# Loop peeling and wait clean-up in the attention pipeline and the expert phase of a hand-synchronised MoE layer kernel

A Trainium2 kernel in raw Bass, reviewed for correctness before it was run.

## The reference

~~~python
import numpy as np
import jax
import jax.numpy as jnp
def _softmax(x, axis=-1):
    return jax.nn.softmax(x, axis=axis)
def _gelu(x):
    return jax.nn.gelu(x, approximate=True)
def _silu(x):
    return jax.nn.silu(x)
def _sigmoid(x):
    return jax.nn.sigmoid(x)
def _layernorm(x, axis=-1, eps=1e-05):
    m = jnp.mean(x, axis=axis, keepdims=True)
    v = jnp.var(x, axis=axis, keepdims=True)
    return (x - m) / jnp.sqrt(v + eps)
def _scatter_add(tgt, idx, src, axis=0):
    return tgt.at[idx].add(src)
def _segment_sum(src, seg, n):
    return jax.ops.segment_sum(src, seg, n)
kernel_name = 'mk_seq_preln_d1_jaxref_r8_724a04'
def setup_inputs(seed: int=0):
    np.random.seed(seed)
    _w = jnp.asarray
    def _L0_attn_setup():
        import jax, jax.numpy as jnp
        import numpy as np
        B, S, D, H = (4, 1024, 128, 16)
        HD = D // H
        def elu_feature_map(x):
            return jax.nn.elu(x) + 1.0
        key = jax.random.key(seed)
        k1, k2, k3 = jax.random.split(key, 3)
        x = jax.random.normal(k1, (B, S, D), dtype=jnp.float32)
        w_qkv = jax.random.normal(k2, (3 * D, D), dtype=jnp.float32) * D ** (-0.5)
        w_out = jax.random.normal(k3, (D, D), dtype=jnp.float32) * D ** (-0.5)
        return {'x': x, 'w_qkv': w_qkv, 'w_out': w_out}
    _L0_attn_in = _L0_attn_setup()
    def _L0_ffn_setup():
        import jax, jax.numpy as jnp
        import numpy as np
        import math
        B, S, H, I, E = (4, 256, 128, 512, 8)
        TOP_K = 2
        CAPACITY_FACTOR = 1.25
        key = jax.random.key(seed)
        k1, k2, k3, k4, k5 = jax.random.split(key, 5)
        x = jax.random.normal(k1, (B, S, H), dtype=jnp.float32)
        W_router = jax.random.normal(k2, (E, H), dtype=jnp.float32) * (1.0 / math.sqrt(H))
        b_router = jnp.zeros((E,), dtype=jnp.float32)
        experts_inter = jax.random.normal(k3, (E, H, I), dtype=jnp.float32) * 0.02
        experts_out = jax.random.normal(k4, (E, I, H), dtype=jnp.float32) * 0.02
        return {'x': x, 'W_router': W_router, 'b_router': b_router, 'experts_inter': experts_inter, 'experts_out': experts_out}
    _L0_ffn_in = _L0_ffn_setup()
    _d = {'L0_attn_x': _L0_attn_in['x'], 'L0_attn_w_qkv': _L0_attn_in['w_qkv'], 'L0_attn_w_out': _L0_attn_in['w_out'], 'L0_ffn_W_router': _L0_ffn_in['W_router'], 'L0_ffn_b_router': _L0_ffn_in['b_router'], 'L0_ffn_experts_inter': _L0_ffn_in['experts_inter'], 'L0_ffn_experts_out': _L0_ffn_in['experts_out']}
    _x0 = _d['L0_attn_x']
    _d['L0_attn_x'] = jax.random.normal(jax.random.fold_in(jax.random.key(seed), 1), (8, 1024, 128), dtype=_x0.dtype)
    del _x0
    return _d
def reference(L0_attn_x, L0_attn_w_qkv, L0_attn_w_out, L0_ffn_W_router, L0_ffn_b_router, L0_ffn_experts_inter, L0_ffn_experts_out):
    def _L0_attn_ref(x, w_qkv, w_out):
        import jax, jax.numpy as jnp
        import numpy as np
        B, S, D, H = (4, 1024, 128, 16)
        HD = D // H
        def elu_feature_map(x):
            return jax.nn.elu(x) + 1.0
        Bv, Sv, Dv = x.shape
        qkv = (x @ w_qkv.T).reshape(Bv, Sv, 3, H, HD)
        qkv = jnp.transpose(qkv, (2, 0, 3, 1, 4))
        q, k, v = (qkv[0], qkv[1], qkv[2])
        q = elu_feature_map(q)
        k = elu_feature_map(k)
        kv = jnp.einsum('bhsd,bhse->bhde', k, v)
        out = jnp.einsum('bhsd,bhde->bhse', q, kv)
        k_sum = k.sum(axis=2)
        normalizer = jnp.einsum('bhsd,bhd->bhs', q, k_sum)[..., None]
        normalizer = jnp.maximum(normalizer, 1e-06)
        out = (out / normalizer).transpose(0, 2, 1, 3).reshape(Bv, Sv, Dv)
        return out @ w_out.T
    def _L0_ffn_ref(x, W_router, b_router, experts_inter, experts_out):
        import jax, jax.numpy as jnp
        import numpy as np
        import math
        B, S, H, I, E = (4, 256, 128, 512, 8)
        TOP_K = 2
        CAPACITY_FACTOR = 1.25
        b, s, h = x.shape
        e = experts_inter.shape[0]
        T = b * s
        capacity = math.ceil(T / e * CAPACITY_FACTOR)
        x_flat = x.reshape(T, h)
        logits = x_flat @ W_router.T + b_router
        weights_flat = jax.nn.softmax(logits, axis=-1)
        top_vals, top_idx = jax.lax.top_k(weights_flat, TOP_K)
        topk_flat = jnp.zeros_like(weights_flat).at[jnp.arange(T)[:, None], top_idx].set(top_vals)
        routing_mask = (topk_flat > 0).astype(jnp.int32)
        order = jnp.argsort(-routing_mask, axis=0, stable=True)
        sorted_mask = jnp.take_along_axis(routing_mask, order, axis=0)
        sorted_mask = sorted_mask[:capacity]
        sorted_idx = order[:capacity]
        used_tokens = (sorted_idx * sorted_mask).reshape(-1)
        mask_flat = sorted_mask.reshape(-1).astype(x.dtype)
        inputs_tokens = x_flat[used_tokens] * mask_flat[:, None]
        inputs_tokens = inputs_tokens.reshape(capacity, e, h)
        inputs_weights = jnp.take_along_axis(topk_flat, sorted_idx, axis=0)
        hmid = jnp.einsum('ceh,ehi->cei', inputs_tokens, experts_inter)
        hmid = jax.nn.relu(hmid)
        out = jnp.einsum('cei,eih->ceh', hmid, experts_out)
        out = out * inputs_weights[:, :, None]
        combined = jnp.zeros((T, h), dtype=x.dtype).at[used_tokens].add(out.reshape(-1, h))
        return combined.reshape(b, s, h)
    x = L0_attn_x
    x = x + _L0_attn_ref(_layernorm(x, axis=-1), L0_attn_w_qkv, L0_attn_w_out)
    x = x + _L0_ffn_ref(_layernorm(x, axis=-1), L0_ffn_W_router, L0_ffn_b_router, L0_ffn_experts_inter, L0_ffn_experts_out)
    return x
_drawn_inputs = setup_inputs
def setup_inputs(seed=0):
    import zlib
    import numpy as np
    out = dict(_drawn_inputs(seed))
    spreads = {'L0_ffn_b_router': (0.0, 0.8)}
    factors = {'L0_ffn_experts_inter': 2.682}
    for name, (base, spread) in spreads.items():
        noise = np.random.default_rng([zlib.crc32(name.encode()), seed]).standard_normal(out[name].shape)
        drawn = base * np.exp(spread * noise) if base else spread * noise
        out[name] = jnp.asarray(drawn.astype(out[name].dtype))
    for name, factor in factors.items():
        out[name] = (out[name] * factor).astype(out[name].dtype)
    return out
~~~

## The kernel before

This version passed the check below.

~~~python
from contextlib import ExitStack
import concourse.bass as bass
from concourse import mybir
F32 = mybir.dt.float32
BF16 = mybir.dt.bfloat16
I32 = mybir.dt.int32
ALU = mybir.AluOpType
ACT = mybir.ActivationFunctionType
AX = mybir.AxisListType
P = 128
HEADS = 16
TOP = 2
LN_EPS = 1e-5
NORM_MIN = 1e-6
ON_QUEUE = 16
FAR = 16384.0
NO_LOGIT = -3.0e38
class Seq:
    def __init__(self, n, parity, half):
        self.n, self.u, self.half = n, parity, half
    @staticmethod
    def fixed(n):
        return Seq(n, n % 2, n // 2)
    def shift(self, k):
        if isinstance(self.n, int):
            return Seq.fixed(self.n + k)
        v = self.u + k
        return Seq(self.n + k, v % 2, self.half + v // 2)
def wait(eng, sem, value, most=None):
    if isinstance(value, int):
        if most is not None:
            value = min(value, most)
        if value <= 0:
            return
    eng.wait_ge(sem, value)
class Chain:
    def __init__(self, eng, sem, per):
        self.eng, self.sem, self.per = eng, sem, per
    def begin(self, b):
        self.base, self.j = b.n * self.per, 0
    def link(self, ins):
        self.j += 1
        assert self.j <= self.per
        ins.then_inc(self.sem, 1)
        self.eng.wait_ge(self.sem, self.base + self.j)
    def end(self):
        assert self.j == self.per, (self.j, self.per)
def moe_layer(nc, x, w_qkv, w_out, w_router, b_router, w_inter, w_exp_out, out):
    NB, S, D = x.shape
    E, _, I = w_inter.shape
    TILES = S // P
    CH = 2
    TC = TILES // CH
    HD = D // HEADS
    CAP = -(-NB * S * 5 // (E * 4))
    ET = CAP // P
    PAIR = 2
    NCH = ET // PAIR
    IB = I // P
    PAY = D + E + 1
    ON = D + HEADS
    assert D == P and CAP % P == 0 and ET % PAIR == 0 and TC * P == 512
    x_v = x.rearrange("b (p t) d -> b p (t d)", p=P)
    out_v = out.rearrange("b (p t) d -> b p (t d)", p=P)
    out_rows = out.rearrange("b s d -> (b s) d")
    places = nc.dram_tensor("places", [E * CAP, PAY], F32).ap()
    places_v = places.rearrange("(e p t) c -> e p (t c)", e=E, p=P)
    w2_v = w_exp_out.rearrange("e (c p) h -> e p c h", p=P)
    with ExitStack() as ctx:
        def sb(name, shape, dt=F32):
            return ctx.enter_context(nc.sbuf_tensor(name, shape, dt))
        def sem(name):
            return ctx.enter_context(nc.semaphore(name))
        bank = [ctx.enter_context(nc.psum_tensor(f"bank{i}", [P, 512], F32)) for i in range(8)]
        ident = sb("ident", [P, P])
        ident_bf = sb("ident_bf", [P, P], BF16)
        before = sb("before", [P, P], BF16)
        ones_bf = sb("ones_bf", [P, P], BF16)
        head_mask = sb("head_mask", [P, HEADS, HD])
        head_sel = sb("head_sel", [P, HEADS])
        first_e = sb("first_e", [P, TILES, E])
        base_e = sb("base_e", [P, TILES, E])
        bias_e = sb("bias_e", [P, E])
        w_raw = sb("w_raw", [P, 4, P])
        wr_raw = sb("wr_raw", [E, P])
        w_t = sb("w_t", [P, 4, P])
        wr_t = sb("wr_t", [P, E])
        empty = sb("empty", [P, ET, PAY])
        xs = sb("xs", [P, NB, TILES, D])
        st1 = sb("st1", [P, TILES, 6])
        st2 = sb("st2", [P, TILES, 6])
        ln1 = sb("ln1", [P, 10, TILES])
        ln2 = sb("ln2", [P, 10, TILES])
        xn = sb("xn", [P, TILES, D + 1])
        xt = sb("xt", [P, CH, 512])
        kx = sb("kx", [P, CH, 512])
        qx = sb("qx", [P, CH, 512])
        phik = sb("phik", [P, CH, 512])
        phiqt = sb("phiqt", [P, CH, 512])
        g_sb = sb("g_sb", [P, D + 1])
        gt_sb = sb("gt_sb", [P, D])
        kvn = sb("kvn", [P, ON])
        nrm = sb("nrm", [P, CH, TC * HEADS])
        rnrm = sb("rnrm", [P, CH, TC * HEADS])
        on = sb("on", [P, CH, 512])
        ot = sb("ot", [P, CH, 512])
        x1 = sb("x1", [P, TILES, D])
        pay = sb("pay", [P, 2, TILES, PAY])
        x1t = sb("x1t", [P, CH, 512])
        rt = sb("rt", [P, 16, TILES, E])
        rm = sb("rm", [P, 8, TILES])
        mask_bf = sb("mask_bf", [P, TILES, E], BF16)
        seen = sb("seen", [P, E], F32)
        seen_bf = sb("seen_bf", [P, E], BF16)
        choice = sb("choice", [P, TOP, TILES])
        spot = sb("spot", [P, 2, TOP, TILES], I32)
        rows = sb("rows", [P, 2, ET, PAY])
        w1 = sb("w1", [P, 2, I])
        w2 = sb("w2", [P, 2, IB, D])
        rt_t = sb("rt_t", [P, 2, PAIR * P])
        hid = sb("hid", [P, 2, IB, PAIR * P])
        yo = sb("yo", [P, 2, ET, D])
        w_in, wr_in = sem("w_in"), sem("wr_in")
        x_in = [sem(f"x_in{u}") for u in range(2)]
        const_z, const_done, payload_ids = sem("const_z"), sem("const_done"), sem("payload_ids")
        empty_set, empty_stored = sem("empty_set"), sem("empty_stored")
        ones_set = sem("ones_set")
        w_turned, w_kept = sem("w_turned"), sem("w_kept")
        n_chain, var1, ln1_log, root1, xn_ready = (sem(s) for s in ("n_chain", "var1", "ln1_log", "root1", "xn_ready"))
        x_turned = [sem(f"x_turned{c}") for c in range(CH)]
        xt_ready = [sem(f"xt_ready{c}") for c in range(CH)]
        k_made, q_made = sem("k_made"), sem("q_made")
        k_relu, q_relu, k_exp, q_exp = (sem(s) for s in ("k_relu", "q_relu", "k_exp", "q_exp"))
        phik_ready, phiq_ready = sem("phik_ready"), sem("phiq_ready")
        g_half, g_made, g_kept, g_turned, gt_kept, kv_made, kvn_ready = (
            sem(s) for s in ("g_half", "g_made", "g_kept", "g_turned", "gt_kept", "kv_made", "kvn_ready"))
        o_made, o_chain, o_ready = sem("o_made"), sem("o_chain"), sem("o_ready")
        o_turned = [sem(f"o_turned{c}") for c in range(CH)]
        ot_ready = [sem(f"ot_ready{c}") for c in range(CH)]
        y_made, x1_ready, x1_stored = sem("y_made"), sem("x1_ready"), sem("x1_stored")
        b_chain, var2, ln2_log, root2, ln2_ready, pay_x = (
            sem(s) for s in ("b_chain", "var2", "ln2_log", "root2", "ln2_ready", "pay_x"))
        x1_turned = [sem(f"x1_turned{c}") for c in range(CH)]
        x1t_ready = [sem(f"x1t_ready{c}") for c in range(CH)]
        logits_made, logits_kept, c_chain, shifted, exps, mask_ready = (
            sem(s) for s in ("logits_made", "logits_kept", "c_chain", "shifted", "exps", "mask_ready"))
        pool_going = sem("pool_going")
        pos_made, spots_ready = sem("pos_made"), sem("spots_ready")
        sent = [sem(f"sent{u}") for u in range(2)]
        rows_in = [sem(f"rows_in{u}") for u in range(2)]
        w1_in = [sem(f"w1_in{u}") for u in range(2)]
        w2_in = [sem(f"w2_in{u}") for u in range(2)]
        r_turned, rt_ready, h_made, h_act, h_dve, e_made, yo_ready = (
            sem(s) for s in ("r_turned", "rt_ready", "h_made", "h_act", "h_dve", "e_made", "yo_ready"))
        added = [sem(f"added{u}") for u in range(2)]
        b_t0, b_t1, b_k, b_q, b_g, b_o0, b_o1, b_y = bank
        o_bank = [b_o0, b_o1]
        GT0, KV0 = 160, 320
        POS0 = TILES * E
        LOOP = (2, 6)
        def run(eng, step):
            for t in range(-1, LOOP[0]):
                step(Seq.fixed(t) if t >= 0 else None, t)
            with eng.Fori(0, (LOOP[1] - LOOP[0]) // 2) as i:
                for k in range(2):
                    step(Seq(i * 2 + (LOOP[0] + k), (LOOP[0] + k) % 2, i + (LOOP[0] + k) // 2), LOOP[0] + k)
            for t in range(LOOP[1], NB + 2):
                step(Seq.fixed(t), t)
        def stages(b, t):
            def at(k):
                if not 0 <= t - k < NB:
                    return None
                return Seq.fixed(t - k) if b is None else b.shift(-k)
            return at(-1), at(0), at(1), at(2)
        def run_experts(eng, expert, head=None):
            with eng.Fori(0, E // 2) as i:
                for u in range(2):
                    expert(Seq(i * 2 + u, u, i))
        block = ctx.enter_context(nc.Block())
        @block.sync
        def _(sp):
            def load_x(b):
                wait(sp, x_in[b.u], b.half * ON_QUEUE)
                sp.dma_start(xs[:, b.n].rearrange("p t d -> p (t d)"), x_v[b.n]).then_inc(x_in[b.u], ON_QUEUE)
            load_x(Seq.fixed(0))
            sp.dma_start(w_raw[:, 0:3, :], w_qkv.rearrange("(c p) d -> p c d", p=P)).then_inc(w_in, ON_QUEUE)
            sp.dma_start(w_raw[:, 3, :], w_out).then_inc(w_in, ON_QUEUE)
            sp.dma_start(wr_raw[:], w_router).then_inc(w_in, ON_QUEUE)
            sp.dma_start(bias_e[:], b_router.rearrange("(a e) -> a e", a=1).to_broadcast([P, E])).then_inc(wr_in, ON_QUEUE)
            load_x(Seq.fixed(1))
            sp.wait_ge(empty_set, 2)
            for e in range(E):
                sp.dma_start(places_v[e], empty[:].rearrange("p t c -> p (t c)")).then_inc(empty_stored, ON_QUEUE)
            with sp.Fori(1, NB // 2) as i:
                for u in range(2):
                    load_x(Seq(i * 2 + u, u, i))
            def load_expert(e):
                wait(sp, e_made, (e.half - 1) * 2 * NCH + (e.u + 1) * NCH)
                wait(sp, added[e.u], e.half * ET * ON_QUEUE)
                sp.dma_start(rows[:, e.u].rearrange("p t c -> p (t c)"), places_v[e.n]).then_inc(rows_in[e.u], ON_QUEUE)
                sp.dma_start(w1[:, e.u], w_inter[e.n]).then_inc(w1_in[e.u], ON_QUEUE)
                sp.dma_start(w2[:, e.u], w2_v[e.n]).then_inc(w2_in[e.u], ON_QUEUE)
            def store_x1(b):
                sp.wait_ge(x1_ready, b.n * CH + CH)
                sp.dma_start(out_v[b.n], x1[:].rearrange("p t d -> p (t d)")).then_inc(x1_stored, ON_QUEUE)
            with sp.Fori(0, NB) as b:
                store_x1(Seq(b, 0, 0))
            for u in range(2):
                sp.wait_ge(sent[u], NB // 2 * TILES * TOP * ON_QUEUE)
            for u in range(2):
                load_expert(Seq.fixed(u))
            with sp.Fori(1, E // 2) as i:
                for u in range(2):
                    load_expert(Seq(i * 2 + u, u, i))
        @block.gpsimd
        def _(pool):
            g = nc.gpsimd
            g.memset(ident[:], 0.0).then_inc(const_z, 1)
            g.memset(before[:], 1.0).then_inc(const_z, 1)
            g.memset(head_mask[:], 1.0).then_inc(const_z, 1)
            g.memset(head_sel[:], 1.0).then_inc(const_z, 1)
            g.memset(ones_bf[:], 1.0).then_inc(const_done, 1)
            pool.wait_ge(const_z, 4)
            g.affine_select(out=ident[:], in_=ident[:], compare_op=ALU.not_equal, fill=1.0, base=0,
                            pattern=[[-1, P]], channel_multiplier=1).then_inc(const_done, 1)
            g.affine_select(out=before[:], in_=before[:], compare_op=ALU.is_gt, fill=0.0, base=0,
                            pattern=[[1, P]], channel_multiplier=-1).then_inc(const_done, 1)
            g.affine_select(out=head_mask[:], in_=head_mask[:], compare_op=ALU.is_ge, fill=0.0, base=0,
                            pattern=[[-HD, HEADS], [0, HD]], channel_multiplier=1).then_inc(const_z, 1)
            g.affine_select(out=head_sel[:], in_=head_sel[:], compare_op=ALU.is_ge, fill=0.0, base=0,
                            pattern=[[-HD, HEADS]], channel_multiplier=1).then_inc(const_z, 1)
            pool.wait_ge(const_z, 6)
            g.affine_select(out=head_mask[:], in_=head_mask[:], compare_op=ALU.is_ge, fill=0.0, base=HD - 1,
                            pattern=[[HD, HEADS], [0, HD]], channel_multiplier=-1).then_inc(const_done, 1)
            g.affine_select(out=head_sel[:], in_=head_sel[:], compare_op=ALU.is_ge, fill=0.0, base=HD - 1,
                            pattern=[[HD, HEADS]], channel_multiplier=-1).then_inc(const_done, 1)
            g.iota(first_e[:], pattern=[[0, TILES], [-1, E]], base=E, channel_multiplier=0,
                   allow_small_or_imprecise_dtypes=True).then_inc(const_done, 1)
            g.iota(base_e[:], pattern=[[0, TILES], [CAP, E]], base=int(FAR), channel_multiplier=0,
                   allow_small_or_imprecise_dtypes=True).then_inc(const_done, 1)
            for u in range(2):
                g.iota(pay[:, u, :, D + E].bitcast(I32), pattern=[[1, TILES]], base=(u - 2) * S,
                       channel_multiplier=TILES).then_inc(payload_ids, 1)
            def send(b):
                for t in range(TILES):
                    for k in range(TOP):
                        if t == 0 and k == 0:
                            pool.wait_ge(empty_stored, E * ON_QUEUE)
                            pool.wait_ge(spots_ready, b.n + 1)
                            pool.sem_inc(pool_going, 1)
                        g.indirect_dma_start(
                            out=places, out_offset=bass.IndirectOffsetOnAxis(ap=spot[:, b.u, k, t:t + 1], axis=0),
                            in_=pay[:, b.u, t, :], in_offset=None, bounds_check=E * CAP - 1,
                            oob_is_err=False).then_inc(sent[b.u], ON_QUEUE)
            with pool.Fori(0, NB // 2) as i:
                for u in range(2):
                    send(Seq(i * 2 + u, u, i))
            def add(e):
                if e.u == 1:
                    pool.wait_ge(added[0], (e.half + 1) * (ET * ON_QUEUE))
                else:
                    pool.wait_ge(added[1], e.half * (ET * ON_QUEUE))
                for m in range(NCH):
                    pool.wait_ge(x1_stored, NB * ON_QUEUE)
                    pool.wait_ge(yo_ready, e.n * NCH + (m + 1))
                    pool.sem_inc(pool_going, 1)
                    for k in range(PAIR):
                        t = m * PAIR + k
                        g.indirect_dma_start(
                            out=out_rows,
                            out_offset=bass.IndirectOffsetOnAxis(ap=rows[:, e.u, t, D + E:PAY].bitcast(I32), axis=0),
                            in_=yo[:, e.u, t, :], in_offset=None, bounds_check=NB * S - 1, oob_is_err=False,
                            compute_op=ALU.add).then_inc(added[e.u], ON_QUEUE)
            run_experts(pool, add)
            for u in range(2):
                pool.wait_ge(added[u], E // 2 * ET * ON_QUEUE)
        @block.tensor
        def _(pe):
            mm, turn = nc.tensor.matmul, nc.tensor.transpose
            pe.wait_ge(const_done, 7)
            pe.wait_ge(w_in, 3 * ON_QUEUE)
            for c in range(4):
                turn(b_t0[:, c * P:(c + 1) * P], w_raw[:, c, :], ident[:])
            turn(b_t1[:, 0:E], wr_raw[:], ident[0:E, 0:E]).then_inc(w_turned, 1)
            def step(b, t):
                n_, a, bb, c_ = stages(b, t)
                def turn_x(c):
                    if c == 0:
                        pe.wait_ge(xn_ready, a.n + 1)
                        wait(pe, x1t_ready[1], a.n - 2)
                    else:
                        wait(pe, ot_ready[1], a.n - 1)
                    dst = b_t1 if c else b_t0
                    for k in range(TC):
                        ins = turn(dst[:, k * P:(k + 1) * P], xn[:, c * TC + k, 0:D], ident[:])
                    ins.then_inc(x_turned[c], 1)
                def make_o(c):
                    if c == 0:
                        pe.wait_ge(kvn_ready, bb.n + 1)
                    pe.wait_ge(phiq_ready, bb.n * CH + (c + 1))
                    wait(pe, o_ready, bb.n * CH + c)
                    for k in range(TC):
                        ins = mm(o_bank[k // 2][:, (k % 2) * 256:(k % 2) * 256 + ON],
                                 phiqt[:, c, k * P:(k + 1) * P], kvn[:], start=True, stop=True)
                    ins.then_inc(o_made, 1)
                def turn_x1(c):
                    if c == 0:
                        pe.wait_ge(pay_x, c_.n + 1)
                        wait(pe, xt_ready[0], c_.n + 3, NB)
                    else:
                        pe.wait_ge(x1t_ready[0], c_.n + 1)
                    for k in range(TC):
                        ins = turn(b_t0[:, k * P:(k + 1) * P], pay[:, c_.u, c * TC + k, 0:D], ident[:])
                    ins.then_inc(x1_turned[c], 1)
                def make_kq(c):
                    pe.wait_ge(xt_ready[c], a.n + 1)
                    wait(pe, phik_ready, a.n * CH + c)
                    for k in range(TC):
                        ins = mm(b_k[:, k * P:(k + 1) * P], xt[:, c, k * P:(k + 1) * P], w_t[:, 1, :],
                                 start=True, stop=True)
                    ins.then_inc(k_made, 1)
                    wait(pe, phiq_ready, a.n * CH + c)
                    mm(b_q[:], w_t[:, 0, :], xt[:, c, :], start=True, stop=True).then_inc(q_made, 1)
                def turn_o(c):
                    pe.wait_ge(o_ready, bb.n * CH + (c + 1))
                    if c == 0:
                        wait(pe, xt_ready[1], bb.n + 2, NB)
                    else:
                        pe.wait_ge(ot_ready[0], bb.n + 1)
                    for k in range(TC):
                        ins = turn(b_t1[:, k * P:(k + 1) * P], on[:, c, k * P:(k + 1) * P], ident[:])
                    ins.then_inc(o_turned[c], 1)
                def route(c):
                    pe.wait_ge(x1t_ready[c], c_.n + 1)
                    if c == 0:
                        wait(pe, spots_ready, c_.n)
                        pe.wait_ge(x1_ready, c_.n * CH + CH)
                    for k in range(TC):
                        j = c * TC + k
                        ins = mm(b_y[:, j * E:(j + 1) * E], x1t[:, c, k * P:(k + 1) * P], wr_t[:],
                                 start=True, stop=True)
                    if c == 1:
                        ins.then_inc(logits_made, 1)
                def make_g(c):
                    pe.wait_ge(phik_ready, a.n * CH + (c + 1))
                    if c == 0:
                        wait(pe, kvn_ready, a.n)
                    for k in range(TC):
                        ins = mm(b_g[:, 0:D + 1], phik[:, c, k * P:(k + 1) * P], xn[:, c * TC + k, :],
                                 start=(c == 0 and k == 0), stop=(c == 1 and k == TC - 1))
                    ins.then_inc(g_made if c else g_half, 1)
                def make_y(c):
                    pe.wait_ge(ot_ready[c], bb.n + 1)
                    if c == 0:
                        wait(pe, logits_kept, bb.n)
                    else:
                        pe.wait_ge(x1_ready, bb.n * CH + 1)
                    for k in range(TC):
                        ins = mm(b_y[:, k * P:(k + 1) * P], ot[:, c, k * P:(k + 1) * P], w_t[:, 3, :],
                                 start=True, stop=True)
                    ins.then_inc(y_made, 1)
                def positions():
                    pe.wait_ge(mask_ready, c_.n + 1)
                    wait(pe, x1_ready, (c_.n + 2) * CH, NB * CH)
                    pos = b_y[:, POS0:2 * POS0].rearrange("p (t e) -> p t e", e=E)
                    mm(pos, ones_bf[:], seen_bf[:].rearrange("p (a e) -> p a e", a=1).to_broadcast([P, TILES, E]),
                       start=True, stop=False)
                    for j in range(TILES):
                        m = mask_bf[:, j:j + 1, :]
                        if j < TILES - 1:
                            mm(pos[:, j + 1:, :], ident_bf[:], m.to_broadcast([P, TILES - 1 - j, E]),
                               start=False, stop=False)
                        ins = mm(pos, before[:], m.to_broadcast([P, TILES, E]), start=False, stop=(j == TILES - 1))
                    ins.then_inc(pos_made, 1)
                if a:
                    turn_x(0)
                if bb:
                    make_o(0)
                if a:
                    turn_x(1)
                if c_:
                    turn_x1(0)
                if a:
                    make_kq(0)
                if bb:
                    turn_o(0)
                if c_:
                    route(0)
                if bb:
                    make_o(1)
                if c_:
                    turn_x1(1)
                if a:
                    make_kq(1)
                    make_g(0)
                if c_:
                    route(1)
                if bb:
                    turn_o(1)
                    make_y(0)
                if a:
                    make_g(1)
                if bb:
                    make_y(1)
                if a:
                    pe.wait_ge(g_kept, a.n + 1)
                    turn(b_g[:, GT0:GT0 + P], g_sb[:, 0:D], ident[:]).then_inc(g_turned, 1)
                if c_:
                    positions()
                if a:
                    pe.wait_ge(gt_kept, a.n + 1)
                    mm(b_g[:, KV0:KV0 + P], gt_sb[:], w_t[:, 2, :], start=True, stop=True).then_inc(kv_made, 1)
            pe.wait_ge(w_kept, 1)
            run(pe, step)
            pe.wait_ge(spots_ready, NB)
            def expert(e):
                def turn_rows(m):
                    if m == 0:
                        pe.wait_ge(rows_in[e.u], (e.half + 1) * ON_QUEUE)
                    wait(pe, rt_ready, e.n * NCH + (m - 1)) if m >= 1 or e.u == 1 else None
                    for k in range(PAIR):
                        ins = turn(bank[(e.u * NCH + m) % 2][:, k * P:(k + 1) * P],
                                   rows[:, e.u, m * PAIR + k, 0:D], ident[:])
                    ins.then_inc(r_turned, 1)
                def hidden(m):
                    if m == 0:
                        pe.wait_ge(w1_in[e.u], (e.half + 1) * ON_QUEUE)
                    pe.wait_ge(rt_ready, e.n * NCH + (m + 1))
                    v = (e.u * NCH + m) % 2
                    for i in range(IB):
                        ins = mm(bank[2 + 2 * v + i // 2][:, (i % 2) * 256:(i % 2) * 256 + PAIR * P],
                                 w1[:, e.u, i * P:(i + 1) * P], rt_t[:, v, :], start=True, stop=True)
                    ins.then_inc(h_made, 1)
                def expert_out(m):
                    if m == 0:
                        pe.wait_ge(w2_in[e.u], (e.half + 1) * ON_QUEUE)
                    pe.wait_ge(h_act, e.n * NCH + (m + 1))
                    pe.wait_ge(h_dve, e.n * NCH + (m + 1))
                    if m >= 1 or e.u == 1:
                        wait(pe, yo_ready, e.n * NCH + (m - 1))
                    v = (e.u * NCH + m) % 2
                    for k in range(PAIR):
                        for i in range(IB):
                            ins = mm(bank[6 + v][:, k * P:(k + 1) * P], hid[:, v, i, k * P:(k + 1) * P],
                                     w2[:, e.u, i, :], start=(i == 0), stop=(i == IB - 1))
                    ins.then_inc(e_made, 1)
                return turn_rows, hidden, expert_out
            with pe.Fori(0, E // 2) as i:
                chunks = []
                for u in range(2):
                    e = Seq(i * 2 + u, u, i)
                    chunks += [(expert(e), m) for m in range(NCH)]
                (turn_rows, _, _), m = chunks[0]
                turn_rows(m)
                for j, ((turn_rows, hidden, expert_out), m) in enumerate(chunks):
                    if j + 1 < len(chunks):
                        chunks[j + 1][0][0](chunks[j + 1][1])
                    hidden(m)
                    if j:
                        chunks[j - 1][0][2](chunks[j - 1][1])
                chunks[-1][0][2](chunks[-1][1])
        @block.scalar
        def _(act):
            f = nc.scalar.activation
            def step(b, t):
                n_, a, bb, c_ = stages(b, t)
                def keep_xt(c):
                    act.wait_ge(x_turned[c], a.n + 1)
                    wait(act, q_made, (a.n - 1) * CH + (c + 1))
                    nc.scalar.copy(xt[:, c, :], (b_t1 if c else b_t0)[:]).then_inc(xt_ready[c], 1)
                def keep_x1t(c):
                    act.wait_ge(x1_turned[c], c_.n + 1)
                    wait(act, logits_made, c_.n)
                    nc.scalar.copy(x1t[:, c, :], b_t0[:]).then_inc(x1t_ready[c], 1)
                def keep_ot(c):
                    act.wait_ge(o_turned[c], bb.n + 1)
                    wait(act, y_made, (bb.n - 1) * CH + (c + 1)) if not (isinstance(bb.n, int) and bb.n == 0) else None
                    nc.scalar.copy(ot[:, c, :], b_t1[:]).then_inc(ot_ready[c], 1)
                def exps_kq(c):
                    for made, relu, done, ready, src, dst in (
                            (k_made, k_relu, k_exp, phik_ready, b_k, kx), (q_made, q_relu, q_exp, phiq_ready, b_q, qx)):
                        act.wait_ge(made, a.n * CH + (c + 1))
                        wait(act, ready, (a.n - 1) * CH + (c + 1))
                        f(dst[:, c, :], src[:], ACT.Relu, scale=-1.0).then_inc(relu, 1)
                    for relu, done, dst in ((k_relu, k_exp, kx), (q_relu, q_exp, qx)):
                        act.wait_ge(relu, a.n * CH + (c + 1))
                        f(dst[:, c, :], dst[:, c, :], ACT.Exp, scale=-1.0).then_inc(done, 1)
                def rough_root(s, ln, var, log, root):
                    act.wait_ge(var, s.n + 1)
                    f(ln[:, 5, :], ln[:, 4, :], ACT.Ln).then_inc(log, 1)
                    act.wait_ge(log, s.n + 1)
                    f(ln[:, 6, :], ln[:, 5, :], ACT.Exp, scale=-0.5).then_inc(root, 1)
                if a:
                    keep_xt(0)
                    keep_xt(1)
                if c_:
                    keep_x1t(0)
                if a:
                    exps_kq(0)
                if bb:
                    keep_ot(0)
                if c_:
                    keep_x1t(1)
                if a:
                    exps_kq(1)
                if bb:
                    keep_ot(1)
                if c_:
                    act.wait_ge(shifted, c_.n + 1)
                    f(rt[:, 1], rt[:, 1], ACT.Exp).then_inc(exps, 1)
                if a:
                    act.wait_ge(g_made, a.n + 1)
                    wait(act, kvn_ready, a.n)
                    nc.scalar.copy(g_sb[:], b_g[:, 0:D + 1]).then_inc(g_kept, 1)
                    act.wait_ge(g_turned, a.n + 1)
                    nc.scalar.copy(gt_sb[:], b_g[:, GT0:GT0 + P]).then_inc(gt_kept, 1)
                if bb:
                    rough_root(bb, ln2, var2, ln2_log, root2)
                if n_:
                    rough_root(n_, ln1, var1, ln1_log, root1)
                if bb:
                    wait(act, sent[bb.u], bb.half * (TILES * TOP * ON_QUEUE))
                    act.wait_ge(ln2_ready, bb.n + 1)
                    for j in range(TILES):
                        ins = f(pay[:, bb.u, j, 0:D], x1[:, j, :], ACT.Identity, bias=ln2[:, 9, j:j + 1],
                                scale=ln2[:, 8, j:j + 1])
                    ins.then_inc(pay_x, 1)
            run(act, step)
            def expert(e):
                for m in range(NCH):
                    v = (e.u * NCH + m) % 2
                    act.wait_ge(r_turned, e.n * NCH + (m + 1))
                    if m >= 1 or e.u == 1:
                        wait(act, h_made, e.n * NCH + (m - 1))
                    nc.scalar.copy(rt_t[:, v, :], bank[v][:, 0:PAIR * P]).then_inc(rt_ready, 1)
                    act.wait_ge(h_made, e.n * NCH + (m + 1))
                    if m >= 1 or e.u == 1:
                        wait(act, e_made, e.n * NCH + (m - 1))
                    f(hid[:, v, 0:2, :].rearrange("p i n -> p (i n)"), bank[2 + 2 * v][:], ACT.Relu).then_inc(h_act, 1)
            run_experts(act, expert)
        @block.vector
        def _(dve):
            v = nc.vector
            v.memset(empty[:], 0.0).then_inc(empty_set, 1)
            dve.wait_ge(empty_set, 1)
            v.memset(empty[:, :, D + E].bitcast(I32), NB * S).then_inc(empty_set, 1)
            v.memset(xn[:, :, D:D + 1], 1.0)
            v.memset(seen[:], 0.0)
            v.memset(seen_bf[:], 0.0).then_inc(ones_set, 1)
            nch, bch, cch, och = (Chain(dve, n_chain, 7), Chain(dve, b_chain, 7), Chain(dve, c_chain, 20),
                                  Chain(dve, o_chain, 2 * CH))
            def spread(ch, st, ln, var):
                v.tensor_tensor(ln[:, 0, :], st[:, :, 1], st[:, :, 4], ALU.add)
                v.tensor_tensor(ln[:, 1, :], st[:, :, 1], st[:, :, 4], ALU.subtract)
                ch.link(v.tensor_tensor(ln[:, 3, :], st[:, :, 2], st[:, :, 5], ALU.add))
                v.tensor_scalar(ln[:, 2, :], ln[:, 0, :], 0.5, None, ALU.mult)
                ch.link(v.tensor_tensor(ln[:, 1, :], ln[:, 1, :], ln[:, 1, :], ALU.mult))
                ch.link(v.scalar_tensor_tensor(out=ln[:, 3, :], in0=ln[:, 1, :], scalar=D / 4.0, in1=ln[:, 3, :],
                                               op0=ALU.mult, op1=ALU.add))
                v.tensor_scalar(ln[:, 4, :], ln[:, 3, :], 1.0 / D, LN_EPS, ALU.mult, ALU.add).then_inc(var, 1)
            def newton(ch, ln):
                ch.link(v.tensor_tensor(ln[:, 7, :], ln[:, 6, :], ln[:, 6, :], ALU.mult))
                ch.link(v.scalar_tensor_tensor(out=ln[:, 7, :], in0=ln[:, 7, :], scalar=-0.5, in1=ln[:, 4, :],
                                               op0=ALU.mult, op1=ALU.mult))
                ch.link(v.scalar_tensor_tensor(out=ln[:, 8, :], in0=ln[:, 7, :], scalar=1.5, in1=ln[:, 6, :],
                                               op0=ALU.add, op1=ALU.mult))
            def step(b, t):
                n_, a, bb, c_ = stages(b, t)
                def normalise_o(c):
                    dve.wait_ge(o_made, bb.n * CH + (c + 1))
                    wait(dve, o_turned[c], bb.n)
                    for h in range(2):
                        src = o_bank[h][:].rearrange("p (k n) -> p k n", n=256)[:, :, D:ON]
                        ins = v.tensor_scalar(nrm[:, c, h * 2 * HEADS:(h + 1) * 2 * HEADS].rearrange("p (k n) -> p k n", k=2),
                                              src, NORM_MIN, None, ALU.max)
                    och.link(ins)
                    och.link(v.reciprocal(rnrm[:, c, :], nrm[:, c, :]))
                    for h in range(2):
                        src = o_bank[h][:].rearrange("p (k n) -> p k n", n=256)[:, :, 0:D]
                        r = rnrm[:, c, h * 2 * HEADS:(h + 1) * 2 * HEADS].rearrange("p (k h a) -> p k h a", k=2, a=1)
                        ins = v.tensor_tensor(
                            on[:, c, h * 256:(h + 1) * 256].rearrange("p (k h j) -> p k h j", k=2, j=HD),
                            src.rearrange("p k (h j) -> p k h j", j=HD), r.to_broadcast([P, 2, HEADS, HD]), ALU.mult)
                    ins.then_inc(o_ready, 1)
                def feature_map(c):
                    dve.wait_ge(k_exp, a.n * CH + (c + 1))
                    wait(dve, g_made if c else g_half, a.n)
                    v.scalar_tensor_tensor(out=phik[:, c, :], in0=b_k[:], scalar=0.0, in1=kx[:, c, :],
                                           op0=ALU.max, op1=ALU.add).then_inc(phik_ready, 1)
                    dve.wait_ge(q_exp, a.n * CH + (c + 1))
                    wait(dve, o_made, (a.n - 1) * CH + (c + 1))
                    v.scalar_tensor_tensor(out=phiqt[:, c, :], in0=b_q[:], scalar=0.0, in1=qx[:, c, :],
                                           op0=ALU.max, op1=ALU.add).then_inc(phiq_ready, 1)
                def residual(c):
                    dve.wait_ge(y_made, bb.n * CH + (c + 1))
                    if c == 0:
                        wait(dve, x1_stored, bb.n * ON_QUEUE)
                        wait(dve, pay_x, bb.n)
                    v.tensor_tensor(x1[:, c * TC:(c + 1) * TC, :], b_y[:].rearrange("p (t d) -> p t d", d=D),
                                    xs[:, bb.n, c * TC:(c + 1) * TC, :], ALU.add).then_inc(x1_ready, 1)
                    dve.wait_ge(x1_ready, bb.n * CH + (c + 1))
                    for k in range(TC):
                        ins = v.bn_stats(st2[:, c * TC + k, :], x1[:, c * TC + k, :])
                    if c == 1:
                        bch.link(ins)
                        spread(bch, st2, ln2, var2)
                def wide(m):
                    return m.rearrange("p (t a) -> p t a", a=1).to_broadcast([P, TILES, E])
                def choose_first():
                    cch.begin(c_)
                    dve.wait_ge(logits_made, c_.n + 1)
                    v.tensor_tensor(rt[:, 0], b_y[:, 0:TILES * E].rearrange("p (t e) -> p t e", e=E),
                                    bias_e[:].rearrange("p (a e) -> p a e", a=1).to_broadcast([P, TILES, E]),
                                    ALU.add).then_inc(logits_kept, 1)
                    dve.wait_ge(logits_kept, c_.n + 1)
                    cch.link(v.tensor_reduce(rm[:, 0, :], rt[:, 0], AX.X, ALU.max))
                    v.tensor_tensor(rt[:, 1], rt[:, 0], wide(rm[:, 0, :]), ALU.subtract).then_inc(shifted, 1)
                    cch.link(v.tensor_tensor(rt[:, 3], rt[:, 0], wide(rm[:, 0, :]), ALU.is_equal))
                    cch.link(v.tensor_tensor(rt[:, 3], rt[:, 3], first_e[:], ALU.mult))
                    cch.link(v.tensor_reduce(rm[:, 1, :], rt[:, 3], AX.X, ALU.max))
                    cch.link(v.tensor_tensor(rt[:, 5], rt[:, 3], wide(rm[:, 1, :]), ALU.is_equal))
                    cch.link(v.scalar_tensor_tensor(out=rt[:, 7], in0=rt[:, 5], scalar=NO_LOGIT, in1=rt[:, 0],
                                                    op0=ALU.mult, op1=ALU.add))
                    cch.link(v.tensor_reduce(rm[:, 2, :], rt[:, 7], AX.X, ALU.max))
                    cch.link(v.tensor_tensor(rt[:, 4], rt[:, 7], wide(rm[:, 2, :]), ALU.is_equal))
                    cch.link(v.tensor_tensor(rt[:, 4], rt[:, 4], first_e[:], ALU.mult))
                    cch.link(v.tensor_reduce(rm[:, 3, :], rt[:, 4], AX.X, ALU.max))
                    cch.link(v.tensor_tensor(rt[:, 6], rt[:, 4], wide(rm[:, 3, :]), ALU.is_equal))
                    v.tensor_tensor(rt[:, 8], rt[:, 5], rt[:, 6], ALU.add)
                def weigh():
                    dve.wait_ge(exps, c_.n + 1)
                    cch.link(v.tensor_reduce(rm[:, 4, :], rt[:, 1], AX.X, ALU.add))
                    cch.link(v.reciprocal(rm[:, 5, :], rm[:, 4, :]))
                    cch.link(v.tensor_tensor(rt[:, 2], rt[:, 1], wide(rm[:, 5, :]), ALU.mult))
                    wait(dve, pos_made, c_.n)
                    cch.link(v.scalar_tensor_tensor(out=mask_bf[:], in0=rt[:, 2], scalar=0.0, in1=rt[:, 8],
                                                    op0=ALU.is_gt, op1=ALU.mult))
                    v.tensor_copy(seen_bf[:], seen[:]).then_inc(mask_ready, 1)
                    v.tensor_copy(pay[:, c_.u, :, D:D + E], rt[:, 2])
                    v.tensor_scalar(pay[:, c_.u, :, D + E].bitcast(I32), pay[:, c_.u, :, D + E].bitcast(I32),
                                    2 * S, None, ALU.add)
                    v.tensor_reduce(rm[:, 6, :], mask_bf[:].rearrange("p t e -> p e t"), AX.X, ALU.add)
                    cch.link(v.scalar_tensor_tensor(out=rt[:, 9], in0=mask_bf[:], scalar=-FAR, in1=base_e[:],
                                                    op0=ALU.mult, op1=ALU.add))
                def find_places():
                    dve.wait_ge(pos_made, c_.n + 1)
                    pos = b_y[:, POS0:2 * POS0].rearrange("p (t e) -> p t e", e=E)
                    v.tensor_tensor(seen[:], seen[:], rm[:, 6, :], ALU.add)
                    v.tensor_scalar(rt[:, 10], pos, float(CAP), FAR, ALU.is_ge, ALU.mult)
                    cch.link(v.tensor_tensor(rt[:, 11], pos, rt[:, 9], ALU.add))
                    wait(dve, sent[c_.u], c_.half * (TILES * TOP * ON_QUEUE))
                    cch.link(v.tensor_tensor(rt[:, 12], rt[:, 11], rt[:, 10], ALU.add))
                    cch.link(v.tensor_tensor(
                        rt[:, 13:15].rearrange("p k t e -> p k (t e)"), rt[:, 5:7].rearrange("p k t e -> p k (t e)"),
                        rt[:, 12:13].rearrange("p k t e -> p k (t e)").to_broadcast([P, TOP, TILES * E]), ALU.mult))
                    cch.link(v.tensor_reduce(choice[:], rt[:, 13:15], AX.X, ALU.add))
                    v.tensor_copy(spot[:, c_.u], choice[:]).then_inc(spots_ready, 1)
                    cch.end()
                if bb:
                    och.begin(bb)
                    normalise_o(0)
                if a:
                    feature_map(0)
                if bb:
                    normalise_o(1)
                if c_:
                    choose_first()
                if a:
                    feature_map(1)
                if bb:
                    bch.begin(bb)
                    residual(0)
                if c_:
                    weigh()
                if bb:
                    residual(1)
                if n_:
                    nch.begin(n_)
                    dve.wait_ge(x_in[n_.u], (n_.half + 1) * ON_QUEUE)
                    for k in range(TILES):
                        ins = v.bn_stats(st1[:, k, :], xs[:, n_.n, k, :])
                    nch.link(ins)
                    spread(nch, st1, ln1, var1)
                if a:
                    dve.wait_ge(kv_made, a.n + 1)
                    wait(dve, o_made, a.n * CH)
                    v.tensor_tensor(kvn[:, 0:D], b_g[:, KV0:KV0 + P], head_mask[:].rearrange("p h j -> p (h j)"),
                                    ALU.mult)
                    v.tensor_scalar(kvn[:, D:ON], head_sel[:], g_sb[:, D:D + 1], None, ALU.mult).then_inc(kvn_ready, 1)
                if c_:
                    find_places()
                if bb:
                    dve.wait_ge(root2, bb.n + 1)
                    newton(bch, ln2)
                    bch.end()
                    v.scalar_tensor_tensor(out=ln2[:, 9, :], in0=ln2[:, 2, :], scalar=-1.0, in1=ln2[:, 8, :],
                                           op0=ALU.mult, op1=ALU.mult).then_inc(ln2_ready, 1)
                if n_:
                    dve.wait_ge(root1, n_.n + 1)
                    newton(nch, ln1)
                    nch.end()
                    wait(dve, g_made, n_.n)
                    for k in range(TILES):
                        ins = v.tensor_scalar(xn[:, k, 0:D], xs[:, n_.n, k, :], ln1[:, 2, k:k + 1],
                                              ln1[:, 8, k:k + 1], ALU.subtract, ALU.mult)
                    ins.then_inc(xn_ready, 1)
            dve.wait_ge(w_turned, 1)
            v.tensor_copy(w_t[:].rearrange("p c d -> p (c d)"), b_t0[:])
            v.tensor_copy(wr_t[:], b_t1[:, 0:E])
            dve.wait_ge(const_done, 7)
            dve.wait_ge(wr_in, ON_QUEUE)
            dve.wait_ge(payload_ids, 2)
            dve.wait_ge(ones_set, 1)
            v.tensor_copy(ident_bf[:], ident[:]).then_inc(w_kept, 1)
            run(dve, step)
            def expert(e):
                for m in range(NCH):
                    w = (e.u * NCH + m) % 2
                    dve.wait_ge(h_made, e.n * NCH + (m + 1))
                    if m >= 1 or e.u == 1:
                        wait(dve, e_made, e.n * NCH + (m - 1))
                    v.tensor_scalar(hid[:, w, 2:4, :].rearrange("p i n -> p (i n)"), bank[3 + 2 * w][:], 0.0, None,
                                    ALU.max).then_inc(h_dve, 1)
                    dve.wait_ge(e_made, e.n * NCH + (m + 1))
                    if m == 0:
                        wait(dve, added[e.u], e.half * (ET * ON_QUEUE))
                    for k in range(PAIR):
                        j = m * PAIR + k
                        ins = v.tensor_scalar(yo[:, e.u, j, :], bank[6 + w][:, k * P:(k + 1) * P],
                                              rows[:, e.u, j, bass.ds(e.n + D, 1)], None, ALU.mult)
                    ins.then_inc(yo_ready, 1)
            run_experts(dve, expert)
_INS = ["L0_attn_x", "L0_attn_w_qkv", "L0_attn_w_out", "L0_ffn_W_router", "L0_ffn_b_router",
        "L0_ffn_experts_inter", "L0_ffn_experts_out"]
_OUTS = [((8, 1024, 128), "float32")]
def kernel(**inputs):
    import numpy as _np
    import concourse.bacc as _bacc
    from concourse import mybir as _mybir
    from concourse.bass_utils import run_bass_kernel_spmd as _run
    nc = _bacc.Bacc("TRN2", target_bir_lowering=False, num_devices=1)
    arrays, args = {}, []
    for name in _INS:
        a = _np.ascontiguousarray(inputs[name])
        arrays[f"in_{name}_dram"] = a
        args.append(nc.dram_tensor(f"in_{name}_dram", a.shape, _mybir.dt.from_np(a.dtype), kind="ExternalInput").ap())
    for i, (shape, dtype) in enumerate(_OUTS):
        dt = _mybir.dt.from_np(_np.dtype(dtype))
        args.append(nc.dram_tensor(f"out_{i}_dram", shape, dt, kind="ExternalOutput").ap())
    moe_layer(nc, *args)
    r = _run(nc, [arrays], core_ids=[0])
    got = tuple(r.results[0][f"out_{i}_dram"] for i in range(len(_OUTS)))
    return got[0]
~~~

## The change

The rolled part of the batch pipeline moves by one step. The first pair of experts is unrolled on every compute engine, so that its buffer-reuse waits are plain integers that `wait` can drop when they are not positive. The special cases that skipped a wait on the first chunk can then go, and the later pairs use one uniform wait rule. A `sent` wait on the vector engine before the scatter indices are rewritten is removed, because the scalar engine already waits on the same count earlier in the same batch's dependency chain.

~~~diff
--- before.py
+++ after.py
@@ -156,9 +156,9 @@
         b_t0, b_t1, b_k, b_q, b_g, b_o0, b_o1, b_y = bank
         o_bank = [b_o0, b_o1]
         GT0, KV0 = 160, 320
         POS0 = TILES * E
-        LOOP = (2, 6)
+        LOOP = (3, 7)
         def run(eng, step):
             for t in range(-1, LOOP[0]):
                 step(Seq.fixed(t) if t >= 0 else None, t)
             with eng.Fori(0, (LOOP[1] - LOOP[0]) // 2) as i:
@@ -171,12 +171,14 @@
                 if not 0 <= t - k < NB:
                     return None
                 return Seq.fixed(t - k) if b is None else b.shift(-k)
             return at(-1), at(0), at(1), at(2)
-        def run_experts(eng, expert, head=None):
-            with eng.Fori(0, E // 2) as i:
-                for u in range(2):
-                    expert(Seq(i * 2 + u, u, i))
+        def run_pairs(eng, pair):
+            pair([Seq.fixed(0), Seq.fixed(1)])
+            with eng.Fori(1, E // 2) as i:
+                pair([Seq(i * 2, 0, i), Seq(i * 2 + 1, 1, i)])
+        def run_experts(eng, expert):
+            run_pairs(eng, lambda pair: [expert(e) for e in pair])
         block = ctx.enter_context(nc.Block())
         @block.sync
         def _(sp):
             def load_x(b):
@@ -416,9 +418,9 @@
             def expert(e):
                 def turn_rows(m):
                     if m == 0:
                         pe.wait_ge(rows_in[e.u], (e.half + 1) * ON_QUEUE)
-                    wait(pe, rt_ready, e.n * NCH + (m - 1)) if m >= 1 or e.u == 1 else None
+                    wait(pe, rt_ready, e.n * NCH + (m - 1))
                     for k in range(PAIR):
                         ins = turn(bank[(e.u * NCH + m) % 2][:, k * P:(k + 1) * P],
                                    rows[:, e.u, m * PAIR + k, 0:D], ident[:])
                     ins.then_inc(r_turned, 1)
@@ -435,31 +437,28 @@
                     if m == 0:
                         pe.wait_ge(w2_in[e.u], (e.half + 1) * ON_QUEUE)
                     pe.wait_ge(h_act, e.n * NCH + (m + 1))
                     pe.wait_ge(h_dve, e.n * NCH + (m + 1))
-                    if m >= 1 or e.u == 1:
-                        wait(pe, yo_ready, e.n * NCH + (m - 1))
+                    wait(pe, yo_ready, e.n * NCH + (m - 1))
                     v = (e.u * NCH + m) % 2
                     for k in range(PAIR):
                         for i in range(IB):
                             ins = mm(bank[6 + v][:, k * P:(k + 1) * P], hid[:, v, i, k * P:(k + 1) * P],
                                      w2[:, e.u, i, :], start=(i == 0), stop=(i == IB - 1))
                     ins.then_inc(e_made, 1)
                 return turn_rows, hidden, expert_out
-            with pe.Fori(0, E // 2) as i:
-                chunks = []
-                for u in range(2):
-                    e = Seq(i * 2 + u, u, i)
-                    chunks += [(expert(e), m) for m in range(NCH)]
-                (turn_rows, _, _), m = chunks[0]
-                turn_rows(m)
+            def pair(experts):
+                chunks = [(expert(e), m) for e in experts for m in range(NCH)]
                 for j, ((turn_rows, hidden, expert_out), m) in enumerate(chunks):
+                    if j == 0:
+                        turn_rows(m)
                     if j + 1 < len(chunks):
                         chunks[j + 1][0][0](chunks[j + 1][1])
                     hidden(m)
                     if j:
                         chunks[j - 1][0][2](chunks[j - 1][1])
-                chunks[-1][0][2](chunks[-1][1])
+                expert_out(m)
+            run_pairs(pe, pair)
         @block.scalar
         def _(act):
             f = nc.scalar.activation
             def step(b, t):
@@ -473,9 +472,9 @@
                     wait(act, logits_made, c_.n)
                     nc.scalar.copy(x1t[:, c, :], b_t0[:]).then_inc(x1t_ready[c], 1)
                 def keep_ot(c):
                     act.wait_ge(o_turned[c], bb.n + 1)
-                    wait(act, y_made, (bb.n - 1) * CH + (c + 1)) if not (isinstance(bb.n, int) and bb.n == 0) else None
+                    wait(act, y_made, (bb.n - 1) * CH + (c + 1))
                     nc.scalar.copy(ot[:, c, :], b_t1[:]).then_inc(ot_ready[c], 1)
                 def exps_kq(c):
                     for made, relu, done, ready, src, dst in (
                             (k_made, k_relu, k_exp, phik_ready, b_k, kx), (q_made, q_relu, q_exp, phiq_ready, b_q, qx)):
@@ -529,14 +528,12 @@
             def expert(e):
                 for m in range(NCH):
                     v = (e.u * NCH + m) % 2
                     act.wait_ge(r_turned, e.n * NCH + (m + 1))
-                    if m >= 1 or e.u == 1:
-                        wait(act, h_made, e.n * NCH + (m - 1))
+                    wait(act, h_made, e.n * NCH + (m - 1))
                     nc.scalar.copy(rt_t[:, v, :], bank[v][:, 0:PAIR * P]).then_inc(rt_ready, 1)
                     act.wait_ge(h_made, e.n * NCH + (m + 1))
-                    if m >= 1 or e.u == 1:
-                        wait(act, e_made, e.n * NCH + (m - 1))
+                    wait(act, e_made, e.n * NCH + (m - 1))
                     f(hid[:, v, 0:2, :].rearrange("p i n -> p (i n)"), bank[2 + 2 * v][:], ACT.Relu).then_inc(h_act, 1)
             run_experts(act, expert)
         @block.vector
         def _(dve):
@@ -647,9 +644,8 @@
                     pos = b_y[:, POS0:2 * POS0].rearrange("p (t e) -> p t e", e=E)
                     v.tensor_tensor(seen[:], seen[:], rm[:, 6, :], ALU.add)
                     v.tensor_scalar(rt[:, 10], pos, float(CAP), FAR, ALU.is_ge, ALU.mult)
                     cch.link(v.tensor_tensor(rt[:, 11], pos, rt[:, 9], ALU.add))
-                    wait(dve, sent[c_.u], c_.half * (TILES * TOP * ON_QUEUE))
                     cch.link(v.tensor_tensor(rt[:, 12], rt[:, 11], rt[:, 10], ALU.add))
                     cch.link(v.tensor_tensor(
                         rt[:, 13:15].rearrange("p k t e -> p k (t e)"), rt[:, 5:7].rearrange("p k t e -> p k (t e)"),
                         rt[:, 12:13].rearrange("p k t e -> p k (t e)").to_broadcast([P, TOP, TILES * E]), ALU.mult))
@@ -716,10 +712,9 @@
             def expert(e):
                 for m in range(NCH):
                     w = (e.u * NCH + m) % 2
                     dve.wait_ge(h_made, e.n * NCH + (m + 1))
-                    if m >= 1 or e.u == 1:
-                        wait(dve, e_made, e.n * NCH + (m - 1))
+                    wait(dve, e_made, e.n * NCH + (m - 1))
                     v.tensor_scalar(hid[:, w, 2:4, :].rearrange("p i n -> p (i n)"), bank[3 + 2 * w][:], 0.0, None,
                                     ALU.max).then_inc(h_dve, 1)
                     dve.wait_ge(e_made, e.n * NCH + (m + 1))
                     if m == 0:
~~~

## The check

The check is the build for the chip, then a run in the instruction-level simulator with its race detector on. The run must end, and the outputs must be finite and agree with the reference within bounds. The ways it can end:

A. it passes
B. a data race: two accesses to the same memory (SBUF, PSUM or DRAM) that nothing orders, a PSUM bank conflict among them
C. a semaphore race: a wait that different increments can meet, or an increment or clear that is not ordered with a wait and can change what the wait sees
D. deadlock or hang: instructions wait on each other for ever, whether the build finds the cycle, the simulator stops, or the run times out
E. NaN or inf turns up in an output or on the way
F. wrong values: finite, but they differ from the reference by more than the check allows
G. a read of memory that was never written or still holds another tile's data, or an access out of bounds
H. the build refuses the kernel: no space, an operand or instruction that the hardware rules do not allow, or a check of the builder such as low-precision accumulation
I. the chip stops the program with an error

## The review, before the run

**Removed `sent` wait in `find_places` (least trusted).** `spot[:, c_.u]` is read by the indirect DMAs of batch n-2 and rewritten by DVE for batch n.
- ACT still runs `wait(act, sent[bb.u], bb.half * (TILES * TOP * ON_QUEUE))` for batch n before it writes `pay`, and then raises `pay_x`.
- PE's `turn_x1(0)` waits `pay_x >= c_.n + 1`. After that come `x1_turned`, ACT's `keep_x1t`, `x1t_ready`, PE's `route` and `logits_made`. DVE waits on `logits_made` in `choose_first`, ahead of `find_places`.
- Take n=2. ACT waits `sent[0] >= 256` at step 3. That is 8 tiles × 2 choices × 16, all of batch 0. DVE rewrites `spot[:, 0]` at step 4.
- Batch n's own sends need `spots_ready >= n+1`, so no newer increment can fill that count.
- `weigh` already wrote `pay[:, c_.u, :, D:D + E]`, which the same DMAs read, on this indirect order alone. The earlier version passed that way.
- The deleted line was not a chain link, so `cch.end()` still counts 20.

**`LOOP = (3, 7)`.** Steps -1 to 2 are fixed, two trips cover 3 to 6, and 7 to 9 are fixed.
- In the rolled steps the stages span batches 1 to 7, so no stage should be absent.
- k=0 gives n=2i+3, parity 1, half i+1. k=1 gives n=2i+4, parity 0, half i+2.
- Shifting by -2 from the odd step gives 2i+1, parity 1, half i. Shifting by +1 from the even step gives 2i+5, parity 1, half i+2. Both are right.
- `most` is ignored for register values. At step 6 the capped waits are `xt_ready[0] >= 7`, `xt_ready[1] >= 7` and `x1_ready >= 12`, all below their caps of 8, 8 and 16. The tail steps are integers and are clipped.

**`keep_ot`.** At batch 0 the wait values are -1 and 0, and `wait` skips both. Behaviour is unchanged.

**Expert pairs.** CAP is 1280, ET is 10 and NCH is 5, so a pair has ten chunks. The v parity therefore matches global chunk g across pairs.
- The peeled pair covers experts 0 and 1. `Fori(1, E // 2)` covers 2 to 7. No expert is lost or repeated.
- The smallest register wait in the loop is 2·5-1 = 9, so none is negative.
- New waits at g=10 are `rt_ready >= 9`, `h_made >= 9`, `e_made >= 9` and `yo_ready >= 9`. Each asks only for chunk 8.
- PE issues `expert_out(8)` and `expert_out(9)` before `turn_rows(10)`. DVE's `yo` for chunk 8 needs only `e_made >= 9`. No cycle appears.
- DVE's `added[0] >= 160` at expert 2 needs expert 0's ten adds. Those follow `yo_ready` 1 to 5 and `x1_stored`.
- In `pair`, `turn_rows` for the first chunk still comes first. The trailing `expert_out(m)` uses the last chunk's names, so the issue order is as before.
- Banks 2 to 5: `hidden(g)` follows `expert_out(g-2)`, which waited on `h_act` and `h_dve`. This also holds across the pair boundary.
- Phase change: `pe.wait_ge(spots_ready, NB)` still guards the banks reused by the experts.

**Loads and stores.** `load_expert` is untouched. It waits on `e_made` for the weights and `added` for `rows` and the gates. Pool's `wait_ge(added[1], 0)` in the peeled pair is a literal zero and is met at once.

**Build, shapes and numerics.** `bass.ds(e.n + D, 1)` now also gets an integer start, giving the same [P, 1] operand. No buffer, shape, dtype or arithmetic changed. Every initialisation stays in place, and only static code size grows.

Chances: A 93%, B 2.5%, C 1%, D 1.5%, E 0.3%, F 0.5%, G 0.3%, H 0.7%, I 0.2%.
Forecast: A

## The result

The version passed the check.

## Which parts matter

Each of these was run through the same check:

- the change without its part at lines 477 to 538 (from `wait(act, y_made, (bb.n - 1) * CH + (c + 1)) if not (isinstance(bb.n, `) of the kernel before: passed the check
- the change without its part at lines 651 to 721 (from `wait(dve, sent[c_.u], c_.half * (TILES * TOP * ON_QUEUE))`) of the kernel before: passed the check

## Why

**The deleted `sent` wait.** `find_places` lost `wait(dve, sent[c_.u], c_.half * (TILES * TOP * ON_QUEUE))`. For batch n, `spot[:, c_.u]` must not be rewritten while batch n-2's indirect DMAs still read it.

The same count is still waited on by the scalar engine, in `wait(act, sent[bb.u], bb.half * (TILES * TOP * ON_QUEUE))`, before it writes `pay` and raises `pay_x`. From there the order runs through `pe.wait_ge(pay_x, c_.n + 1)`, `x1_turned`, `x1t_ready` and `logits_made`. It reaches DVE at `dve.wait_ge(logits_made, c_.n + 1)` in `choose_first`, earlier in DVE's stream than `find_places`.

For n = 2 the count is 1 × 8 × 2 × 16 = 256, which is every DMA of batch 0. Batch 2's own DMAs cannot supply it, because they wait for `spots_ready` to reach 3. Had ACT's wait been deleted as well, nothing would have ordered the rewrites of `pay` and `spot` after those DMAs, which is a race (not run).

**The dropped guards and the peeled pair.** `wait` skips a value only when it is a Python integer that is not positive. At expert 0, chunk 0, the uniform rule gives 0·5 + (0 − 1) = −1. In the peeled pair that is an integer and is skipped. `Fori(1, E // 2)` starts at expert 2, where the value is 9.

Dropping the guards while leaving the loop at `Fori(0, E // 2)` would have issued a register-held wait of −1 on the first trip. Its effect is not shown (not run).

**The waits gained at pair boundaries.** The earlier version skipped these on every `m == 0`, `e.u == 0` chunk and passed; a pass alone does not show that they were implied, but the code does. At global chunk 10 (expert 2, m = 0):
- PE's `rt_ready >= 9` follows from the 10 that `hidden` waited for at chunk 9.
- ACT's `h_made >= 9` follows from its own wait for 10 at chunk 9.
- DVE's `e_made >= 9` follows from its own wait for 10 before the last `yo`.
- ACT's `e_made >= 9` follows from `h_made >= 11`, since PE issues `hidden(10)` after `expert_out(8)` and `expert_out(9)`.
- PE's `yo_ready >= 9` follows from `h_dve >= 11`, since DVE's chunk 10 comes after its `yo` for chunk 8.

Each added wait is already implied where it stands, so it blocks nothing that was not blocked before and closes no new cycle.

**`LOOP = (3, 7)`.** The two trips cover steps 3 to 6. `stages` decides which stages exist from the trace-time t of the first trip, so every stage must exist on both trips. Step 6 reaches batch 7 as `n_` and batch 4 as `c_`, so it holds. An upper bound of 9 would have asked for batch 8 at step 7 (not run).

The clip `most` does nothing for register values. At step 6 the uncapped waits are 7, 7 and 12, against limits of 8, 8 and 16.

**What the runs settle.** Each run put one range back to its old form, and both passed. The first restored `keep_ot`'s special case and ACT's guards. The second restored the `sent` wait and DVE's guard.

So neither cleaned-up form is needed for the pass, and the old guards on ACT, or on DVE, also work with the peeled loop; PE's old guards were not restored in any run. `keep_ot` is unchanged in effect, since its values at batch 0 are −1 and 0. The loop shift, the peel and the PE rewrite stood in every run, so no run isolates them. Their safety rests on the counts above and on the full version passing.

## On a chip

No chip run is shown. The reuse of `spot` rests on the full count on `sent[u]`, 256 for each earlier batch of that parity, which the Trainium skill's page on DMA bandwidth and descriptors supports, because it says that only the full increment means the data has landed. Several implied waits also rest on same-engine program order; for TensorE the PSUM page says matmuls complete in program order, while timing with the shifted loop is not settled by a simulator pass.

## The review in hindsight

The forecast was right. The deciding step was the trace from ACT's remaining `sent` wait through `pay_x`, `x1_turned`, `x1t_ready` and `logits_made` to DVE. It was backed by the observation that `weigh` already wrote `pay[:, c_.u, :, D:D + E]` on that indirect order in the version that passed.

The count of 256, and the check that batch n's own sends cannot fill it, closed the semaphore side. The value 9 at the first register-held trip closed the question of the dropped guards.

One step stopped early. The review showed that the new boundary waits ask only for chunk 8 and make no cycle, but it did not say that each was already implied by an earlier wait or by engine order. That would have explained why the earlier guards were safe, and why restoring them on ACT or DVE also passes.

## What to carry to other kernels

When a wait is deleted as redundant, find the remaining wait on the same count, follow it link by link to the engine that lost its own, and check that no newer increment can fill the count. When a helper drops non-positive waits only for Python integers, check, before removing a first-trip guard, that the first trip is unrolled, and compute the smallest value that stays in a register. When a rolled loop's bounds move, check that every stage exists on every trip and that clips applied only to integers are not needed inside it.
